# A change to a kernel

A Trainium2 kernel in raw Bass. Each change is traced through the code before it is run; then its result is given, and at the end why.

## The kernel

This version passes the check below. Parts that the changes do not touch are left out, as marked.

~~~python
from contextlib import ExitStack
import concourse.bass as bass
from concourse import mybir
F32 = mybir.dt.float32
F32R = mybir.dt.float32r
I32 = mybir.dt.int32
ALU = mybir.AluOpType
ACT = mybir.ActivationFunctionType
AX_X = mybir.AxisListType.X
P = 128
B, S, DM = 16, 64, 512
TOK = B * S
NT = TOK // P
KT = DM // P
NKV, G, HD = 8, 4, 128
# ... lines 16 to 22 left out
E_, R_ = 8, 16
GC = E_ * R_ + E_ + 2
# ... lines 25 to 36 left out
def schedule(rms, project, attend, last=True):
    split = [("WS", c) for c in range(G)]
    if not project:
        ev = [("WP", 7), ("T", 0)] if rms else [("T", 0), ("WP", 7)]
# ... lines 41 to 44 left out
    ev = [("U", 0), ("WP", 7), ("U", 1)] + split + [("U", 2), ("T", 0), ("U", 3)]
# ... lines 46 to 57 left out
    return ev if attend else [e for e in ev if e[0] not in ("WS", "T", "PV", "WO", "WP")]
# ... lines 59 to 70 left out
def program(nc, a):
    with ExitStack() as ctx:
# ... lines 73 to 76 left out
        X = keep("X", [P, NT * DM])
        xTh = keep("xTh", [P, KT, TOK], F32R)
        xTl = keep("xTl", [P, KT, TOK], F32R)
        cTh = keep("cTh", [P, KT, TOK], F32R)
        cTl = keep("cTl", [P, KT, TOK], F32R)
        ident = keep("ident", [P, P])
# ... lines 83 to 89 left out
        pb = [ctx.enter_context(nc.psum_tensor(f"pb{i}", [P, 512], F32)) for i in range(8)]
        xT, cT = (xTh, xTl), (cTh, cTl)
        with ExitStack() as sa:
            def sb(name, shape, dt=F32):
                return sa.enter_context(nc.sbuf_tensor(name, shape, dt))
# ... lines 95 to 126 left out
            def sb(name, shape, dt=F32):
                return sx.enter_context(nc.sbuf_tensor(name, shape, dt))
# ... lines 129 to 168 left out
            def sb(name, shape, dt=F32):
                return sf.enter_context(nc.sbuf_tensor(name, shape, dt))
# ... lines 171 to 179 left out
            f_c = sb("f_c", [P, 2, TOK])
        with ExitStack() as sg:
            def sb(name, shape, dt=F32):
                return sg.enter_context(nc.sbuf_tensor(name, shape, dt))
            NGW = KT * DM + KT * GC + DM
            g_raw = sb("g_raw", [P, NGW])
            g_h = sb("g_h", [P, NGW], F32R)
# ... lines 187 to 193 stand in the diff
            g_rec = sb("g_rec", [P, 2, NT])
            g_ad = sb("g_ad", [P, NT, E_])
            g_w = sb("g_w", [P, NT, E_])
            g_wn = sb("g_wn", [P, NT, E_])
# ... lines 198 to 205 stand in the diff
        def mm3(out, w, x, start, stop):
            (w_hi, w_lo), (x_hi, x_lo) = w, x
            nc.tensor.matmul(out, w_hi, x_hi, start=start, stop=False)
            nc.tensor.matmul(out, w_hi, x_lo, start=False, stop=False)
            return nc.tensor.matmul(out, w_lo, x_hi, start=False, stop=stop)
        def xtile(t):
            return X[:, t * DM:(t + 1) * DM] if isinstance(t, int) else X[:, bass.ds(t * DM, DM)]
# ... lines 213 to 220 left out
        ln_bn = sem("ln_bn")
# ... lines 222 to 227 left out
        xt_ready = sem("xt_ready")
        LN_NORMS = {"attn0": 0, "xattn0": 1, "ffn0": 2, "attn1": 3, "xattn1": 4, "ffn1": 5}
        XT_NORMS = {"xattn0": 0, "ffn0": 1, "attn1": 2, "xattn1": 3}
# ... lines 231 to 254 left out
        ld_w = [sem(f"ld_w{c}") for c in range(6)]
        ld_o = [sem(f"ld_o{c}") for c in range(4)]
        ld_b = sem("ld_b")
        xs = {n: sem("x_" + n) for n in (
            "w0", "w1", "w2", "wsp", "wos", "woc", "u", "u_out", "bm", "bc", "zero", "cin", "ctin0", "ctin1", "xhi", "xsp", "chi",
            "csp", "k", "kmax", "kneg", "kexp", "kt", "ekt", "g", "gt", "m", "krz", "mr", "q", "qmax", "qsub", "qexp",
            "qsum", "qrec", "qn", "qt", "qcp", "out", "oc", "osq", "var", "sd", "rd", "y", "r", "xcp")}
# ... lines 262 to 268 stand in the diff
                    "attn1": (A["x_added"], 128), "xattn1": (A["x_added"], 192)}[name]
        def dve_norm_stats(dve, name, t, src):
            n = 8 * LN_NORMS[name]
            nc.vector.bn_stats(st6[:, t, :], src).then_inc(ln_bn, 1)
            dve.wait_ge(ln_bn, n + t + 1)
            nc.vector.bn_aggr(mv[:, t, :], st6[:, t, :]).then_inc(ln_ag, 1)
            dve.wait_ge(ln_ag, n + t + 1)
            nc.vector.tensor_scalar(var_eps[:, t:t + 1], mv[:, t, 1:2], EPS, None, ALU.add).then_inc(ln_stat, 1)
        def pool_norm_root(pool, name, t):
            n = 8 * LN_NORMS[name]
# ... lines 279 to 281 left out
        def dve_normalise(dve, name, t, src, dst):
            dve.wait_ge(ln_rstd, 8 * LN_NORMS[name] + t + 1)
            nc.vector.tensor_scalar(dst, src, mv[:, t, 0:1], rstd[:, t:t + 1],
                                    ALU.subtract, ALU.mult).then_inc(ln_done, 1)
        def pe_transpose_tile(pe, name, t, bank, free):
            n = 8 * XT_NORMS[name]
            pe.wait_ge(ln_done, 8 * LN_NORMS[name] + t + 1)
            wait(pe, *free) if t < 2 else pe.wait_ge(xt_ready, n + t - 1)
            for k in range(KT):
                last = nc.tensor.transpose(bank[:, k * P:(k + 1) * P], X[:, t * DM + k * P:t * DM + (k + 1) * P],
                                           ident[:, :])
            last.then_inc(xt_done, 1)
        def act_transpose_tile(act, name, t, bank):
            n = 8 * XT_NORMS[name]
            act.wait_ge(xt_done, n + t + 1)
            nc.scalar.activation(xTh[:, :, t * P:(t + 1) * P], bank[:, :].rearrange("p (k n) -> p k n", k=KT),
                                 ACT.Copy).then_inc(xt_hi, 1)
        def dve_transpose_tile(dve, name, t, bank):
            n = 8 * XT_NORMS[name]
            dve.wait_ge(xt_hi, n + t + 1)
            nc.vector.tensor_tensor(xTl[:, :, t * P:(t + 1) * P], bank[:, :].rearrange("p (k n) -> p k n", k=KT),
                                    f32(xTh[:, :, t * P:(t + 1) * P]), ALU.subtract).then_inc(xt_ready, 1)
        class Stage:
# ... lines 305 to 310 left out
            def unit_read(self, i, u):
                if u < 0:
                    i, u = i - 1, u + 12
                if not self.rms:
                    return self.at("proj_free", 12 * i + u + 1)
                if u < 4:
                    return A["kv_free"], 4 * i + u + 1
                return A["q_free"], 8 * i + u - 3
# ... lines 319 to 331 left out
        stages = [
            Stage("attn0", 0, False, None, a["a0_in"], a["a0_out"], a["causal"], False, HD ** -0.5),
            Stage("attn1", 1, False, "ffn0", a["a1_in"], a["a1_out"], a["alibi"], True, HD ** -0.5),
            Stage("xattn1", 2, True, "attn1", a["a2_in"], a["a2_out"], a["mask"], False, 1.0),
# ... lines 336 to 338 left out
        def input_quarter(n):
            half, k = n // 2, 2 * (n % 2)
            cols = slice(half * HALF, (half + 1) * HALF)
# ... lines 342 to 346 left out
        def sp_attention(sp, st):
# ... lines 348 to 363 left out
            if st.name == "attn0":
# ... lines 365 to 370 left out
                sp.dma_start(ident[:, :], a["ident"]).then_inc(const_in, 16)
# ... lines 372 to 376 left out
            for c in range(2 if st.name == "attn0" else 0, 5):
                load_w(0, c, c)
            if st.name == "attn0":
# ... lines 380 to 405 left out
        def pe_attention(pe, st):
            def unit(i, u):
# ... lines 408 to 411 left out
                if not (isinstance(i, int) and i == 0 and u < 2):
                    wait(pe, *st.unit_read(i, u - 2))
                bank = pb[u % 2]
                w = lambda k: (wh[:, c, k, :], wl[:, c, k, :])
                if kind != "kv":
                    cols = slice(n * HALF, (n + 1) * HALF)
                    for k in range(KT):
                        if st.name == "attn0" and isinstance(i, int) and u < 2 and k % 2 == 0:
                            pe.wait_ge(x0_ready, 2 * u + k // 2 + 1)
                        last = mm3(bank[:, :], w(k), (xTh[:, k, cols], xTl[:, k, cols]), k == 0, k == KT - 1)
                else:
                    for m in range(2):
                        t = 2 * n + m
                        for k in range(KT):
                            last = mm3(bank[:, 2 * m * HD:2 * (m + 1) * HD],
# ... lines 427 to 429 left out
            def scores(i, j):
                g, n = j // 2, j % 2
                u = (4 if st.rms else 2) + j
                wait(pe, *st.unit_read(i, u))
# ... lines 434 to 452 left out
            def transpose_k(i, n):
# ... lines 454 to 458 left out
                for m in range(4):
                    last = nc.tensor.transpose(pb[7][:, m * P:(m + 1) * P], kst[:, 4 * n + m, :], ident[:, :])
                last.then_inc(A["kt_done"], 1)
            def transpose_v(i, n):
                if st.name == "attn0" and isinstance(i, int) and i == 0:
# ... lines 464 to 466 left out
                for m in range(4):
                    last = nc.tensor.transpose(pb[7][:, m * P:(m + 1) * P], vst[:, 4 * n + m, :], ident[:, :])
                last.then_inc(A["vt_done"], 1)
            def transpose_probs(i, t):
                st.need(pe, "p_ready", 8 * i + t + 1)
                st.need(pe, "pt_ready", 8 * i + t)
                for g in range(G):
                    last = nc.tensor.transpose(pb[4][:, g * P:(g + 1) * P], probs[:, t, g, :], ident[:, :])
                last.then_inc(A["t_done"], 1)
            def probs_v(i, t):
# ... lines 477 to 479 left out
                mm3(pb[5][:, :], (vh[:, t, :], vl[:, t, :]), (pth[:, :], ptl[:, :]), True,
                    True).then_inc(A["pv_done"], 1)
            def project_out(i, t):
                st.need(pe, "o_ready", 8 * i + t + 1)
                st.need(pe, "x_added", 8 * i + t)
                for g in range(G):
                    if t == 0:
                        st.need(pe, "wo_ready", 4 * i + g + 1)
                    last = mm3(pb[6][:, :], (oth[:, t % 2, g * P:(g + 1) * P], otl[:, t % 2, g * P:(g + 1) * P]),
# ... lines 489 to 510 left out
            if st.name != "attn0":
                pe.wait_ge(const_set, 2)
                pe.wait_ge(xt_ready, 8 * (2 if st.name == "attn1" else 3))
            if st.rms:
                pe.wait_ge(fs["c"], 4)
            run(0, schedule(st.rms, True, False))
            run(1, schedule(st.rms, True, True, False))
            with pe.Fori(2, NKV) as i:
                run(i, schedule(st.rms, True, True))
            i = NKV
            for kind, t in schedule(st.rms, False, True):
                run(i, [(kind, t)])
                if st.name == "attn0" and (kind, t) == ("WO", 4):
# ... lines 524 to 532 stand in the diff
                if kind == "kv":
                    for m in range(2):
                        st.need(act, "k_ss", 8 * i + 2 * n + m)
                        wait(act, *st.unit_read(i, u))
                        st.need(act, "k_ms", 4 * (i - 1) + n + 1)
                        nc.scalar.activation(junk[:, :], kst[:, 2 * n + m, :], ACT.Square,
                                             accum_out=kss[:, 2 * n + m:2 * n + m + 1]).then_inc(A["k_ss"], 1)
                    return
# ... lines 541 to 545 left out
                cols = slice(n * HALF, (n + 1) * HALF)
# ... lines 547 to 552 left out
                nc.scalar.activation(dst, pb[u % 2][:, :],
                                     ACT.Copy).then_inc(A["q_free" if st.rms else "proj_free"], 1)
            def k_scale(i, n):
                st.need(act, "kt_done", 2 * i + n + 1)
                st.need(act, "kf_ready", 1)
                nc.scalar.activation(k_sb[:, n * HALF:(n + 1) * HALF], pb[7][:, :], ACT.Copy,
                                     scale=kfac[:, 0:1]).then_inc(A["kt_ready"], 1)
            def v_high(i, n):
                st.need(act, "vt_done", 2 * i + n + 1)
                nc.scalar.activation(vh[:, 4 * n:4 * n + 4, :], pb[7][:, :].rearrange("p (t d) -> p t d", t=4),
                                     ACT.Copy).then_inc(A["v_hi"], 1)
# ... lines 564 to 567 left out
            def run(i, events):
                for kind, n in events:
# ... lines 570 to 577 left out
                    elif kind == "T":
                        st.need(act, "t_done", 8 * (i - 1) + n + 1)
                        nc.scalar.activation(pth[:, :], pb[4][:, :], ACT.Copy).then_inc(A["pt_hi"], 1)
                    elif kind == "PV":
                        st.need(act, "pv_done", 8 * (i - 1) + n + 1)
                        nc.scalar.activation(oth[:, n % 2, :], pb[5][:, :], ACT.Copy).then_inc(A["o_hi"], 1)
                    elif kind == "WS":
                        if n == 0:
                            st.need(act, "wo_done", 8 * (i - 1))
                        act.wait_ge(ld_o[n], 16 * (NKV * st.index + i))
                        nc.scalar.activation(woh[:, n, :], raw[:, n, :], ACT.Copy).then_inc(A["wo_hi"], 1)
            if st.before:
                act.wait_ge(*stage_end(st.before))
            run(0, later(schedule(st.rms, True, False), ("SC",), 1))
            run(1, later(schedule(st.rms, True, True, False), ("SC",), 1))
            with act.Fori(2, NKV) as i:
                run(i, later(schedule(st.rms, True, True), ("SC",), 1))
            for kind, t in schedule(st.rms, False, True):
                run(NKV, [(kind, t)])
                if st.name == "attn0" and (kind, t) in (("WO", 3), ("WO", 5)):
# ... lines 598 to 606 stand in the diff
                bank = pb[u % 2]
                if kind == "kv":
                    st.need(dve, "proj_done", 12 * i + u + 1)
                    st.need(dve, "v_ready", 2 * (i - 1) + n // 2 + 1)
                    kv = bank[:, :].rearrange("p (t c d) -> p t c d", t=2, c=2)
                    nc.vector.tensor_copy(kst[:, 2 * n:2 * n + 2, :], kv[:, :, 0, :])
                    nc.vector.tensor_copy(vst[:, 2 * n:2 * n + 2, :], kv[:, :, 1, :]).then_inc(A["kv_free"], 1)
            def k_mean_square(i, n):
                st.need(dve, "k_ss", 8 * i + 2 * n + 2)
                nc.vector.tensor_scalar(kms[:, 2 * n:2 * n + 2], kss[:, 2 * n:2 * n + 2], 1.0 / HD, EPS,
                                        ALU.mult, ALU.add).then_inc(A["k_ms"], 1)
# ... lines 618 to 623 left out
            def v_low(i, n):
                st.need(dve, "v_hi", 2 * i + n + 1)
                nc.vector.tensor_tensor(vl[:, 4 * n:4 * n + 4, :], pb[7][:, :].rearrange("p (t d) -> p t d", t=4),
                                        f32(vh[:, 4 * n:4 * n + 4, :]), ALU.subtract).then_inc(A["v_ready"], 1)
            def q_mean_square(i, j):
# ... lines 629 to 631 left out
                nc.vector.tensor_scalar(qms[:, 4 * n:4 * n + 4, g], pb[7][:, 0:4], 1.0 / HD, EPS,
                                        ALU.mult, ALU.add).then_inc(A["ss_out"], 1)
            def scores(i, j):
# ... lines 635 to 646 left out
                for h in range(2):
                    p0, p1 = 64 * h, 64 * h + 64
                    if st.rms:
                        last = nc.vector.tensor_tensor(
                            dst[p0:p1], bank[p0:p1, :, p0:p1],
                            hn(rq, g, n)[p0:p1].rearrange("p (t o) -> p t o", o=1).to_broadcast([64, 4, S]), ALU.mult)
                    else:
                        last = nc.vector.scalar_tensor_tensor(
                            dst[p0:p1], bank[p0:p1, :, p0:p1], st.scale, b[p0:p1].to_broadcast([64, 4, S]),
                            ALU.mult, ALU.add)
                last.then_inc(A["s_out"], 1)
                st.need(dve, "s_out", 8 * i + j + 1)
                if st.rms:
                    nc.vector.tensor_tensor(dst, dst, b.to_broadcast([P, 4, S]), ALU.add).then_inc(A["s_msk"], 1)
                    st.need(dve, "s_msk", 8 * i + j + 1)
                nc.vector.tensor_reduce(hn(smax, g, n), dst, AX_X, ALU.max).then_inc(A["s_max"], 1)
                st.need(dve, "s_max", 8 * i + j + 1)
                nc.vector.tensor_tensor(
                    dst, dst, hn(smax, g, n).rearrange("p (t o) -> p t o", o=1).to_broadcast([P, 4, S]),
                    ALU.subtract).then_inc(A["s_sub"], 1)
            def sums(i, j):
                g, n = j // 2, j % 2
                st.need(dve, "exp_done", 8 * i + j + 1)
                nc.vector.tensor_reduce(hn(ssum, g, n), hn(sc_sb, g, n), AX_X, ALU.add).then_inc(A["s_sum"], 1)
# ... lines 671 to 673 left out
                nc.vector.tensor_tensor(
                    hn(rs2, g, n), hn(rs, g, n).rearrange("p (t o) -> p t o", o=1).to_broadcast([P, 4, 2]),
                    own_half[:, :].rearrange("p (o c) -> p o c", o=1).to_broadcast([P, 4, 2]),
                    ALU.mult).then_inc(A["s_rec"], 1)
            def run(i, events):
                for kind, n in events:
# ... lines 680 to 693 left out
                    elif kind == "T":
                        st.need(dve, "pt_hi", 8 * (i - 1) + n + 1)
                        nc.vector.tensor_tensor(ptl[:, :], pb[4][:, :], f32(pth[:, :]),
                                                ALU.subtract).then_inc(A["pt_ready"], 1)
                    elif kind == "PV":
                        st.need(dve, "o_hi", 8 * (i - 1) + n + 1)
                        nc.vector.tensor_tensor(otl[:, n % 2, :], pb[5][:, :], f32(oth[:, n % 2, :]),
                                                ALU.subtract).then_inc(A["o_ready"], 1)
                    elif kind in ("WO", "WP"):
                        done = 8 * (i - (1 if kind == "WO" else 2)) + n + 1
                        st.need(dve, "wo_done", done)
                        nc.vector.tensor_tensor(xtile(n), pb[6][:, :], xtile(n), ALU.add).then_inc(A["x_added"], 1)
                    elif kind == "WS":
                        st.need(dve, "wo_hi", 4 * (i - 1) + n + 1)
                        nc.vector.tensor_tensor(wol[:, n, :], raw[:, n, :], f32(woh[:, n, :]),
                                                ALU.subtract).then_inc(A["wo_ready"], 1)
            def order(project, attend, last=True):
                ev = schedule(st.rms, project, attend, last)
                both = []
                for e in ev:
# ... lines 714 to 730 left out
            with dve.Fori(2, NKV) as i:
                run(i, order(True, True))
            for kind, t in schedule(st.rms, False, True):
                run(NKV, [(kind, t)])
                if st.name == "attn0" and (kind, t) in (("WO", 2), ("WO", 5)):
                    dve_xattn_setup(dve, int(t == 5))
                if kind == "WO":
                    st.need(dve, "x_added", 56 + t + 1)
                    dve_norm_stats(dve, st.name, t, xtile(t))
                    if t >= 1:
# ... lines 741 to 750 stand in the diff
                pool.wait_ge(ld_w[c], 16 * (NKV * st.index + i + 1))
                st.need(pool, "proj_done", 12 * (i - 1) + st.last_unit_of(c) + 1)
                src = raw[:, slot, :]
                hi, lo = (w[:, c].rearrange("p k n -> p (k n)") for w in (wh, wl))
                carry_waits(pool, pool_passed)
                nc.gpsimd.tensor_scalar(hi, src, 1.0, 0.0, ALU.mult, ALU.add).then_inc(A["w_hi"], 1)
                st.need(pool, "w_hi", 6 * i + c + 1)
                nc.gpsimd.tensor_tensor(lo, src, f32(hi), ALU.subtract).then_inc(A["w_ready"], 1)
            def split_v(i, n):
                st.need(pool, "kv_free", 4 * i + 2 * n + 2)
                st.need(pool, "pv_done", 8 * (i - 1) + 4 * n + 4)
                hi, lo, src = vh[:, 4 * n:4 * n + 4, :], vl[:, 4 * n:4 * n + 4, :], vst[:, 4 * n:4 * n + 4, :]
                carry_waits(pool, pool_passed)
                nc.gpsimd.tensor_scalar(hi, src, 1.0, 0.0, ALU.mult, ALU.add).then_inc(A["v_hi"], 1)
                st.need(pool, "v_hi", 2 * i + n + 1)
                nc.gpsimd.tensor_tensor(lo, src, f32(hi), ALU.subtract).then_inc(A["v_ready"], 1)
            def normalise(i, t):
                st.need(pool, "s_rec", 8 * i + (7 if t < 4 else 8))
                st.need(pool, "t_done", 8 * (i - 1) + t + 1)
                nc.gpsimd.tensor_tensor(
                    probs[:, t, :, :].rearrange("p g (c s) -> p g c s", c=2),
                    sc_sb[:, t, :, :].rearrange("p g (o s) -> p g o s", o=1).to_broadcast([P, G, 2, S]),
                    rs2[:, t, :, :].rearrange("p g (c o) -> p g c o", o=1).to_broadcast([P, G, 2, S]),
# ... lines 774 to 818 left out
            with pool.Fori(1, NKV - 1) as i:
                step(i, True)
            step(NKV - 1, False)
            if st.name == "xattn1":
                pool_split_ffn1(pool, 0)
                pool_split_ffn1(pool, 1)
            for t in range(NT):
                pool_norm_root(pool, st.name, t)
                if st.name == "attn0" and t == 3:
                    pool_xattn_setup(pool)
                if st.name == "attn0" and t == 5:
                    context_low(pool, 0)
                    first_input_low(pool)
                if st.name == "xattn1" and t + 2 < len(G_PARTS):
                    pool_split_ffn1(pool, t + 2)
        XB = dict(k=(pb[0], pb[7]), q=(pb[1], pb[2]), kt=pb[3], qt=pb[4], gm=pb[5], out=pb[6])
        def sp_xattn(sp):
# ... lines 836 to 841 left out
            def load(p):
# ... lines 843 to 845 left out
                if isinstance(p, int):
                    sp.wait_ge(*stage_end("attn0"))
# ... lines 848 to 855 left out
        def x_steps(new, mid, old):
            ev = [("QS", 7, 1), ("XL", 0, 0), ("OUT", 0, 1), ("KT", 7, 1), ("K", 0, 0), ("Q", 0, 0), ("QT", 6, 1)]
            ev += [("K", 1, 0), ("Q", 1, 0), ("QS", 0, 0), ("KT", 0, 0), ("QT", 7, 1), ("Y", 0, 2)]
            ev += [("K", 2, 0), ("Q", 2, 0), ("QS", 1, 0), ("KT", 1, 0), ("G", 1, 1), ("QT", 0, 0)]
            ev += [("XN", 0, 2)]
            ev += [("K", 3, 0), ("Q", 3, 0), ("QS", 2, 0), ("KT", 2, 0), ("QT", 1, 0), ("M", 1, 1)]
            ev += [("K", 4, 0), ("Q", 4, 0), ("QS", 3, 0), ("OUT", 1, 1), ("XT", 0, 2), ("KT", 3, 0), ("QT", 2, 0)]
            ev += [("OC", 0, 1), ("K", 5, 0), ("Q", 5, 0), ("QS", 4, 0), ("KT", 4, 0), ("QT", 3, 0), ("G", 0, 0)]
            ev += [("K", 6, 0), ("Q", 6, 0), ("QS", 5, 0), ("KT", 5, 0), ("QT", 4, 0), ("M", 0, 0)]
            ev += [("K", 7, 0), ("Q", 7, 0), ("QS", 6, 0), ("SP", 0, -1), ("KT", 6, 0), ("QT", 5, 0), ("VAR", 0, 1)]
# ... lines 866 to 888 left out
        def pe_xattn(pe):
            pe.wait_ge(xs["wsp"], 1)
            pe.wait_ge(xs["u_out"], 1)
            def run(p, events):
                for kind, u, age in events:
# ... lines 894 to 924 left out
                    elif kind == "G":
                        wait(pe, xs["ekt"], 8 * q + 4 * u + 4)
                        wait(pe, xs[f"ctin{u}"], 16 * (q + 1))
                        if u == 0:
                            wait(pe, xt_ready, p - 1)
# ... lines 930 to 950 left out
                    elif kind == "VAR":
                        wait(pe, xs["osq"], q + 1)
                        wait(pe, xt_ready, p - 1)
# ... lines 954 to 971 left out
        def act_xattn_setup(act, part):
            if part == 0:
                act.wait_ge(xs["w0"], 16)
                nc.scalar.activation(x_wh[:, :, :], x_wraw[:, :, :], ACT.Copy).then_inc(xs["chi"], 1)
# ... lines 976 to 983 left out
            nc.scalar.activation(x_ch[:, :], x_craw[:, :], ACT.Copy).then_inc(xs["chi"], 1)
            act.wait_ge(ln_done, 1)
            nc.scalar.activation(x_xh[:, :], xtile(0), ACT.Copy).then_inc(xs["xhi"], 1)
        def act_xattn(act):
            act.wait_ge(xs["bc"], 1)
            def split_high(q):
                wait(act, xs["cin"], 16 * (q + 1))
                wait(act, xs["k"], 8 * q)
                nc.scalar.activation(x_ch[:, :], x_craw[:, :], ACT.Copy).then_inc(xs["chi"], 1)
                wait(act, xs["q"], 8 * q)
                nc.scalar.activation(x_xh[:, :], xtile(q), ACT.Copy).then_inc(xs["xhi"], 1)
            def run(p, events):
                for kind, u, age in events:
# ... lines 997 to 1009 left out
                    elif kind == "KT":
                        wait(act, xs["kt"], 8 * q + u + 1)
                        wait(act, xs["g"], 2 * (q - 1) + b + 1)
                        nc.scalar.activation(x_ekT[:, b, :, s * P:(s + 1) * P],
                                             XB["kt"][:, :].rearrange("p (n d) -> p n d", n=4),
                                             ACT.Copy).then_inc(xs["ekt"], 1)
                    elif kind == "QT":
                        wait(act, xs["qt"], 8 * q + u + 1)
                        wait(act, xs["out"], 2 * (q - 1) + b + 1)
                        nc.scalar.activation(x_q[:, b, :, s * P:(s + 1) * P],
                                             XB["qt"][:, :].rearrange("p (h n) -> p h n", h=4),
                                             ACT.Copy).then_inc(xs["qcp"], 1)
                    elif kind == "G":
                        wait(act, xs["g"], 2 * q + u + 1)
                        nc.scalar.activation(x_gt[0:64, u, :], XB["gm"][0:64, :], ACT.Copy).then_inc(xs["gt"], 1)
# ... lines 1025 to 1039 left out
                    elif kind == "XT":
# ... lines 1041 to 1043 left out
                        nc.scalar.activation(xTh[:, :, cols], XB["gm"][:, :].rearrange("p (k n) -> p k n", k=KT),
                                             ACT.Copy).then_inc(xt_hi, 1)
                        wait(act, ln_done, 8 + q + 1)
                        nc.scalar.activation(xtile(q), x_xn[:, :], ACT.Copy).then_inc(xs["xcp"], 1)
# ... lines 1048 to 1058 left out
        def dve_xattn_setup(dve, part):
            if part == 0:
                dve.wait_ge(xs["w1"], 32)
                nc.vector.tensor_reduce(x_wos[:, :], x_wo[:, :, :], AX_X, ALU.add).then_inc(xs["wos"], 1)
                nc.vector.memset(x_eps[:, :], EPS)
                dve.wait_ge(xs["wos"], 1)
                nc.vector.scalar_tensor_tensor(
                    x_woc[:, :, :], x_wos[:, :].rearrange("p (k o) -> p k o", o=1).to_broadcast([P, 4, S]), -1.0 / S,
                    x_wo[:, :, :], ALU.mult, ALU.add).then_inc(xs["woc"], 1)
                return
            dve.wait_ge(xs["bm"], 1)
            nc.vector.tensor_tensor(x_bc[:, :], x_bg[:, 0:1], pb[2][:, 0:1], ALU.subtract).then_inc(xs["bc"], 1)
        def dve_xattn(dve):
            def run(p, events):
                for kind, u, age in events:
                    b, s = u // 4, u % 4
                    q = p - age
                    if kind == "XL":
                        wait(dve, xs["xhi"], q + 1)
                        nc.vector.tensor_tensor(x_xl[:, :], xtile(q), f32(x_xh[:, :]),
                                                ALU.subtract).then_inc(xs["xsp"], 1)
# ... lines 1080 to 1087 left out
                    elif kind == "Q":
                        bank = XB["q"][u % 2][:, :].rearrange("p (h d) -> p h d", h=XH)
                        wait(dve, xs["q"], 8 * q + u + 1)
                        nc.vector.tensor_reduce(x_qmx[:, s, :], bank, AX_X, ALU.max).then_inc(xs["qmax"], 1)
                        wait(dve, xs["qmax"], 8 * q + u + 1)
                        wait(dve, xs["qn"], 8 * q + u - 3)
                        nc.vector.tensor_tensor(
                            x_e[:, s, :].rearrange("p (h d) -> p h d", h=XH), bank,
                            x_qmx[:, s, :].rearrange("p (h o) -> p h o", o=1).to_broadcast([P, XH, XD]),
                            ALU.subtract).then_inc(xs["qsub"], 1)
                    elif kind == "QS":
                        wait(dve, xs["qexp"], 8 * q + u + 1)
                        nc.vector.tensor_reduce(x_qs[:, s, :], x_e[:, s, :].rearrange("p (h d) -> p h d", h=XH), AX_X,
                                                ALU.add).then_inc(xs["qsum"], 1)
# ... lines 1102 to 1107 left out
                    elif kind == "M":
# ... lines 1109 to 1114 left out
                        for h in range(2):
                            r = slice(64 * h, 64 * h + 64)
                            last = nc.vector.scalar_tensor_tensor(
# ... lines 1118 to 1121 left out
                    elif kind == "Y":
# ... lines 1123 to 1126 left out
                        nc.vector.tensor_tensor(x_r[:, :], x_y[:, :], xtile(q), ALU.add).then_inc(xs["r"], 1)
                        wait(dve, xs["r"], q + 1)
                        nc.vector.bn_stats(st6[:, 0, :], x_r[:, :]).then_inc(ln_bn, 1)
                        dve.wait_ge(ln_bn, 8 + q + 1)
# ... lines 1131 to 1133 left out
                        nc.vector.tensor_scalar(var_eps[:, 0:1], mv[:, 0, 1:2], EPS, None,
                                                ALU.add).then_inc(ln_stat, 1)
                    elif kind == "XN":
                        dve.wait_ge(ln_rstd, 8 + q + 1)
                        nc.vector.tensor_scalar(x_xn[:, :], x_r[:, :], mv[:, 0, 0:1], rstd[:, 0:1],
                                                ALU.subtract, ALU.mult).then_inc(ln_done, 1)
                    elif kind == "XT":
# ... lines 1141 to 1143 left out
                        nc.vector.tensor_tensor(xTl[:, :, cols], XB["gm"][:, :].rearrange("p (k n) -> p k n", k=KT),
                                                f32(xTh[:, :, cols]), ALU.subtract).then_inc(xt_ready, 1)
# ... lines 1146 to 1155 left out
        def pool_xattn_setup(pool):
            pool.wait_ge(xs["chi"], 1)
            nc.gpsimd.tensor_tensor(x_wl[:, :, :], x_wraw[:, :, :], f32(x_wh[:, :, :]),
                                    ALU.subtract).then_inc(xs["wsp"], 1)
        def context_low(pool, q):
            wait(pool, xs["chi"], q + 2)
            nc.gpsimd.tensor_tensor(x_cl[:, :], x_craw[:, :], f32(x_ch[:, :]), ALU.subtract).then_inc(xs["csp"], 1)
        def first_input_low(pool):
            pool.wait_ge(xs["xhi"], 1)
            nc.gpsimd.tensor_tensor(x_xl[:, :], xtile(0), f32(x_xh[:, :]), ALU.subtract).then_inc(xs["xsp"], 1)
        def pool_xattn(pool):
            pool.wait_ge(*stage_end("attn0"))
# ... lines 1168 to 1218 left out
        def pe_ffn0(pe, first_half):
            def step(i, units):
# ... lines 1221 to 1233 left out
                for t in range(NT):
                    wait(pe, fs["w"], 3 * i + 3)
                    wait(pe, fs["i"], 4 * i + (2 if t < 4 else 4))
                    wait(pe, fs["add"], 8 * i + t - 1)
# ... lines 1238 to 1246 left out
            pe.wait_ge(xt_ready, 8)
# ... lines 1248 to 1252 left out
        def high_weight(act, i, c):
# ... lines 1254 to 1258 left out
            nc.scalar.activation(f_wh[:, c, :], f_w[:, c, :], ACT.Copy).then_inc(fs["whi"], 1)
        def act_ffn0(act):
# ... lines 1261 to 1264 left out
            def high_hidden(i, u):
# ... lines 1266 to 1268 left out
                nc.scalar.activation(f_ih[:, m, n * HALF:(n + 1) * HALF], f_it[:, u % 2, :],
                                     ACT.Copy).then_inc(fs["ihi"], 1)
# ... lines 1271 to 1285 left out
            for t in range(NT):
                act_transpose_tile(act, "ffn0", t, pb[t % 2])
# ... lines 1288 to 1291 left out
        def dve_ffn0(dve):
# ... lines 1293 to 1297 left out
            def step(i, more, last):
# ... lines 1299 to 1304 left out
                for t in range(NT):
# ... lines 1306 to 1308 left out
                    wait(dve, fs["add"], 8 * (i - 1) + t + 1)
                    nc.vector.tensor_tensor(xtile(t), pb[4 + t % 2][:, :], xtile(t), ALU.add).then_inc(fs["add"], 1)
                    if last:
                        wait(dve, fs["add"], 8 * i + t + 1)
                        dve_norm_stats(dve, "ffn0", t, xtile(t))
                        if t >= 1:
                            dve_normalise(dve, "ffn0", t - 1, xtile(t - 1), xtile(t - 1))
# ... lines 1316 to 1320 left out
            dve_normalise(dve, "ffn0", NT - 1, xtile(NT - 1), xtile(NT - 1))
            for t in range(NT):
                dve_transpose_tile(dve, "ffn0", t, pb[t % 2])
        def low_weight(pool, i, c):
            wait(pool, fs["whi"], 3 * i + c + 1)
            nc.gpsimd.tensor_tensor(f_wl[:, c, :], f_w[:, c, :], f32(f_wh[:, c, :]),
                                    ALU.subtract).then_inc(fs["w"], 1)
        def pool_ffn0(pool):
            def low_hidden(i, u):
                n, m = u // 2, u % 2
                cols = slice(n * HALF, (n + 1) * HALF)
                wait(pool, fs["ihi"], 4 * i + u + 1)
                nc.gpsimd.tensor_tensor(f_il[:, m, cols], f_it[:, u % 2, :], f32(f_ih[:, m, cols]),
                                        ALU.subtract).then_inc(fs["i"], 1)
            def split_context(h):
                pool.wait_ge(fs["cin"], 16 * (h + 1))
                for m in range(2):
                    k = 2 * h + m
                    carry_waits(pool, pool_passed)
                    nc.gpsimd.tensor_scalar(cTh[:, k, :], f_c[:, m, :], 1.0, 0.0, ALU.mult,
                                            ALU.add).then_inc(fs["chi"], 1)
                    pool.wait_ge(fs["chi"], k + 1)
                    nc.gpsimd.tensor_tensor(cTl[:, k, :], f_c[:, m, :], f32(cTh[:, k, :]),
                                            ALU.subtract).then_inc(fs["c"], 1)
# ... lines 1345 to 1362 left out
        G_PARTS = [slice(KT * DM, KT * DM + KT * GC), slice(KT * DM + KT * GC, None)] + \
            [slice(k * DM, (k + 1) * DM) for k in range(KT)]
        def g_part(tile, k, what):
            if what == "base":
                return tile[:, k * DM:(k + 1) * DM]
            if what == "gate":
                return tile[:, KT * DM + k * GC:KT * DM + k * GC + 2 * P]
            return tile[:, KT * DM + KT * GC:]
        def sp_ffn1(sp):
            sp.wait_ge(A["sc_done"], 192)
            sp.dma_start(g_raw[:, KT * DM:KT * DM + KT * GC], a["g_gate"]).then_inc(gs["in0"], 16)
            sp.dma_start(g_raw[:, KT * DM + KT * GC:], a["g_b"]).then_inc(gs["in1"], 16)
            sp.dma_start(g_raw[:, 0:KT * DM], a["g_base"]).then_inc(gs["in2"], 16)
            sp.wait_ge(A["wo_ready"], 96)
            sp.dma_start(g_bb[:, :], a["g_bbase"].to_broadcast([P, DM])).then_inc(gs["in3"], 16)
            sp.dma_start(g_bt[:, :], a["g_bthr"].to_broadcast([P, 1])).then_inc(gs["in3"], 16)
            for t in range(NT):
                sp.wait_ge(ln_done, 8 * LN_NORMS["ffn1"] + t + 1)
# ... lines 1381 to 1383 left out
        def pool_split_ffn1(pool, n):
            cols = G_PARTS[n]
            pool.wait_ge(gs["in0"] if n == 0 else gs["in1"] if n == 1 else gs["in2"], 16)
            nc.gpsimd.tensor_scalar(g_h[:, cols], g_raw[:, cols], 1.0, 0.0, ALU.mult, ALU.add).then_inc(gs["hi"], 1)
            pool.wait_ge(gs["hi"], n + 1)
            nc.gpsimd.tensor_tensor(g_l[:, cols], g_raw[:, cols], f32(g_h[:, cols]),
                                    ALU.subtract).then_inc(gs["w"], 1)
        def pool_ffn1(pool):
            pool.wait_ge(gs["in3"], 32)
            for t in range(NT):
                pool.wait_ge(xt_done, 24 + t + 1)
                nc.gpsimd.tensor_tensor(xtile(t), xtile(t), g_bb[:, :], ALU.add).then_inc(gs["xb"], 1)
# ... lines 1396 to 1402 stand in the diff
                count[0] += 1
                dve.wait_ge(gs["ch"], count[0])
# ... lines 1405 to 1415 stand in the diff
                link(nc.vector.tensor_reduce(g_sum[:, 0, :], g_e[:, :, 0:E_], AX_X, ALU.add))
                link(nc.vector.reciprocal(g_rec[:, :, :], g_sum[:, :, :]))
                link(nc.vector.tensor_tensor(g_ad[:, :, :], g_e[:, :, 0:E_], spread(g_rec[:, 0, :], E_), ALU.mult))
                link(nc.vector.scalar_tensor_tensor(g_w[:, :, :], spread(g_rec[:, 1, :], E_), -0.125,
                                                    g_ad[:, :, :], ALU.mult, ALU.add))
                link(nc.vector.tensor_scalar(g_w[:, :, :], g_w[:, :, :], 0.0, None, ALU.max))
                link(nc.vector.tensor_reduce(g_ws[:, 0, :], g_w[:, :, :], AX_X, ALU.add))
                link(nc.vector.tensor_scalar(g_ws[:, 1, :], g_ws[:, 0, :], 0.0, None, ALU.is_equal))
# ... lines 1424 to 1513 stand in the diff
            sp_attention(sp, stages[0])
            sp_xattn(sp)
            sp_ffn0(sp)
            sp_attention(sp, stages[1])
            sp_attention(sp, stages[2])
            sp_ffn1(sp)
        @block.tensor
# ... lines 1521 to 1528 left out
        def _(act):
            for n in range(4):
                act.wait_ge(xr_in[n], 16)
                nc.scalar.activation(input_split(xTh, n), input_quarter(n)[0], ACT.Copy).then_inc(x0_hi, 1)
# ... lines 1533 to 1539 left out
        def _(dve):
            for n in range(4):
                dve.wait_ge(x0_hi, n + 1)
                nc.vector.tensor_tensor(input_split(xTl, n), input_quarter(n)[0], f32(input_split(xTh, n)),
                                        ALU.subtract).then_inc(x0_ready, 1)
# ... lines 1545 to 1561 left out
def kernel(**inputs):
# ... lines 1563 to 1568 left out
    def chunks(wq, wk, wv, order):
        q = col(wq).reshape(P, KT, NKV, G, HD).transpose(2, 3, 0, 1, 4)
        k = col(wk).reshape(P, KT, NKV, 1, HD).transpose(2, 3, 0, 1, 4)
        w = col(wv).reshape(P, KT, NKV, 1, HD).transpose(2, 3, 0, 1, 4)
        parts = {"q": q, "k": k, "v": w}
        return np.concatenate([parts[o] for o in order], axis=1).reshape(NKV, 6, P, KT * HD)
    def outs(wo):
        return wo.T.reshape(NKV, G, HD, DM)
# ... lines 1577 to 1579 left out
    nq = NKV * G * HD
# ... lines 1581 to 1596 left out
    slopes = ((2.0 ** (-8.0 / (NKV * G))) ** np.arange(1, NKV * G + 1, dtype=np.float32)).astype(np.float32)
    root = np.sqrt(np.maximum(rel, 0).astype(np.float32))
    alibi = np.where(rel[None] >= 0, -slopes[:, None, None] * root[None], np.float32(NEG)).astype(np.float32)
    alibi = alibi.reshape(NKV, G, P, S).transpose(0, 2, 1, 3).reshape(NKV, P, G * S)
    blk = np.kron(np.eye(2), np.full((S, S), 1.0 / S)).astype(np.float32)
    gate = np.concatenate([v["L1_ffn_A_w"].reshape(E_ * R_, DM), v["L1_ffn_W_gate"], v["L1_ffn_W_thr"][None],
                           np.zeros((1, DM), np.float32)], axis=0)
    up = v["L1_ffn_B_w"].transpose(0, 2, 1).reshape(E_ * R_, DM)
    data = {
# ... lines 1606 to 1610 left out
        "ident": np.eye(P, dtype=np.float32),
# ... lines 1612 to 1617 left out
        "a1_in": chunks(wqkv[:nq], wqkv[nq:nq + NKV * HD], wqkv[nq + NKV * HD:], "kqv"),
# ... lines 1619 to 1628 left out
        "g_gate": col(gate).reshape(P, KT * GC),
# ... lines 1630 to 1643 left out
~~~

## The check

Each version is built for the chip and then run in the instruction-level simulator with its race detector on. The run must end, and the outputs must be finite and agree with the reference within bounds. A version can fail by a data race, a semaphore race, a deadlock, NaN or inf, wrong values, a read of memory that it has not written, or a refusal by the build. The simulator fills memory that was never written with NaN and refuses most reads of bytes that still belong to an earlier tile. The race detector takes semaphore waits and drains, with what follows from them, as order. Queue order serves between TensorE's matmuls and transposes, except in the row-tile case below; on another engine it does not order a compute instruction's write after an earlier compute instruction's read, whatever the distance. It also counts as data races, when nothing orders them, two engines on one PSUM bank and 32-partition quadrant, reads included; two matmuls from different row tiles of one tiling mode into one bank and quadrant; and two Pool instructions in which different Q7 cores both read or both write the same 16 partitions, the cores being counted from each operand's start partition. A wait on an engine's compute instruction covers its earlier compute instructions. Most reads of SBUF or PSUM bytes last written under another tensor's name are refused, padding included.

## Change 1, to the kernel above

~~~diff
--- before.py
+++ after.py
@@ -187,7 +187,8 @@
             g_l = sb("g_l", [P, NGW], F32R)
             g_bb = sb("g_bb", [P, DM])
             g_bt = sb("g_bt", [P, 1])
-            g_hid = sb("g_hid", [P, NT, GC])
+            g_hid = sb("g_hid", [P, NT, E_ * R_])
+            g_lg = sb("g_lg", [P, NT, E_ + 2])
             g_mx = sb("g_mx", [P, NT])
             g_e = sb("g_e", [P, NT, E_ + 2])
             g_sum = sb("g_sum", [P, 2, NT])
@@ -198,8 +199,8 @@
             g_ws = sb("g_ws", [P, 2, NT])
             g_wr = sb("g_wr", [P, NT])
             g_z = sb("g_z", [P, NT, P])
-            g_zh = sb("g_zh", [P, 2, P], F32R)
-            g_zl = sb("g_zl", [P, 2, P], F32R)
+            g_zh = sb("g_zh", [P, NT, P], F32R)
+            g_zl = sb("g_zl", [P, NT, P], F32R)
             g_o = sb("g_o", [P, 4, DM])
         def f32(ap):
             return ap.bitcast(F32)
@@ -262,7 +263,7 @@
         fs = {n: sem("f_" + n) for n in (
             "in0", "in1", "in2", "dq", "whi", "w", "gu", "sg", "it", "ihi", "i", "dn", "add", "cin", "chi", "c")}
         gs = {n: sem("g_" + n) for n in (
-            "in0", "in1", "in2", "in3", "hi", "w", "p1", "ev", "ch", "exp", "z", "zt", "zhi", "zr", "p2", "res", "xb",
+            "in0", "in1", "in2", "in3", "hi", "w", "p1", "ev", "hd", "ch", "exp", "z", "zt", "zhi", "zr", "p2", "res", "xb",
             "out0", "out1", "out2", "out3")}
         def stage_end(name):
             return {"attn0": (A["x_added"], 64), "xattn0": (xs["xcp"], 8), "ffn0": (fs["add"], NF * NT),
@@ -524,9 +525,17 @@
                     pe_xattn_setup(pe)
                 if kind == "WO" and t >= 2 and st.name != "attn0":
                     pe_transpose_tile(pe, st.name, t - 2, pb[t % 2], st.unit_read(NKV, -1))
+            if st.name == "xattn1":
+                pe.wait_ge(gs["w"], 2)
+                for t in range(2):
+                    pe_gate(pe, t)
             if st.name != "attn0":
-                for t in (NT - 2, NT - 1):
-                    pe_transpose_tile(pe, st.name, t, pb[t % 2], st.unit_read(NKV, -1))
+                pe_transpose_tile(pe, st.name, NT - 2, pb[0], st.unit_read(NKV, -1))
+            if st.name == "xattn1":
+                for t in range(2, 4):
+                    pe_gate(pe, t)
+            if st.name != "attn0":
+                pe_transpose_tile(pe, st.name, NT - 1, pb[1], st.unit_read(NKV, -1))
         def act_attention(act, st):
             def unit(i, u):
                 kind, g, n = st.units[u]
@@ -598,9 +607,16 @@
                     act_xattn_setup(act, int(t == 5))
                 if kind == "WO" and t >= 2 and st.name != "attn0":
                     act_transpose_tile(act, st.name, t - 2, pb[t % 2])
+            if st.name == "xattn1":
+                for t in range(2):
+                    act_hidden(act, t)
             if st.name != "attn0":
-                for t in (NT - 2, NT - 1):
-                    act_transpose_tile(act, st.name, t, pb[t % 2])
+                act_transpose_tile(act, st.name, NT - 2, pb[0])
+            if st.name == "xattn1":
+                for t in range(2, 4):
+                    act_hidden(act, t)
+            if st.name != "attn0":
+                act_transpose_tile(act, st.name, NT - 1, pb[1])
         def dve_attention(dve, st):
             def unit(i, u):
                 kind, g, n = st.units[u]
@@ -741,10 +757,18 @@
                         dve_normalise(dve, st.name, t - 1, xtile(t - 1), xtile(t - 1))
                 if kind == "WO" and t >= 2 and st.name != "attn0":
                     dve_transpose_tile(dve, st.name, t - 2, pb[t % 2])
+            if st.name == "xattn1":
+                dve_logits(dve, 0)
             dve_normalise(dve, st.name, NT - 1, xtile(NT - 1), xtile(NT - 1))
+            if st.name == "xattn1":
+                dve_logits(dve, 1)
             if st.name != "attn0":
-                for t in (NT - 2, NT - 1):
-                    dve_transpose_tile(dve, st.name, t, pb[t % 2])
+                dve_transpose_tile(dve, st.name, NT - 2, pb[0])
+            if st.name == "xattn1":
+                for t in range(2, 4):
+                    dve_logits(dve, t)
+            if st.name != "attn0":
+                dve_transpose_tile(dve, st.name, NT - 1, pb[1])
         def pool_attention(pool, st):
             def split_chunk(i, c):
                 slot = c if c < 5 else 4
@@ -1396,7 +1420,6 @@
             for t in range(NT):
                 pool_norm_root(pool, "ffn1", t)
         def dve_ffn1(dve):
-            NG = E_ * R_
             count = [0]
             def link(ins):
                 ins.then_inc(gs["ch"], 1)
@@ -1405,11 +1428,11 @@
             def spread(per_tile, n):
                 return per_tile.rearrange("p (t o) -> p t o", o=1).to_broadcast([P, NT, n])
             def route():
-                link(nc.vector.tensor_reduce(g_mx[:, :], g_hid[:, :, NG:NG + E_], AX_X, ALU.max))
+                link(nc.vector.tensor_reduce(g_mx[:, :], g_lg[:, :, 0:E_], AX_X, ALU.max))
                 dve.wait_ge(gs["in3"], 32)
-                nc.vector.tensor_scalar(g_e[:, :, E_:E_ + 2], g_hid[:, :, NG + E_:NG + E_ + 2], g_bt[:, 0:1], -1.0,
+                nc.vector.tensor_scalar(g_e[:, :, E_:E_ + 2], g_lg[:, :, E_:E_ + 2], g_bt[:, 0:1], -1.0,
                                         ALU.add, ALU.mult)
-                nc.vector.tensor_tensor(g_e[:, :, 0:E_], g_hid[:, :, NG:NG + E_], spread(g_mx[:, :], E_),
+                nc.vector.tensor_tensor(g_e[:, :, 0:E_], g_lg[:, :, 0:E_], spread(g_mx[:, :], E_),
                                         ALU.subtract).then_inc(gs["res"], 1)
                 dve.wait_ge(gs["exp"], 1)
                 nc.vector.tensor_scalar(g_sum[:, 1, :], g_e[:, :, E_], 1.0, None, ALU.add)
@@ -1424,90 +1447,104 @@
                 link(nc.vector.tensor_tensor(g_ws[:, 0, :], g_ws[:, 0, :], g_ws[:, 1, :], ALU.add))
                 link(nc.vector.reciprocal(g_wr[:, :], g_ws[:, 0, :]))
                 link(nc.vector.tensor_tensor(g_wn[:, :, :], g_w[:, :, :], spread(g_wr[:, :], E_), ALU.mult))
-            def weigh(t):
+            def weigh(n):
+                rows = slice(4 * n, 4 * n + 4)
+                dve.wait_ge(gs["hd"], 4 * n + 4)
                 nc.vector.scalar_tensor_tensor(
-                    g_z[:, t, :].rearrange("p (e r) -> p e r", e=E_),
-                    g_hid[:, t, 0:NG].rearrange("p (e r) -> p e r", e=E_), 2.0,
-                    g_wn[:, t, :].rearrange("p (e o) -> p e o", o=1).to_broadcast([P, E_, R_]),
+                    g_z[:, rows, :].rearrange("p t (e r) -> p (t e) r", e=E_),
+                    g_hid[:, rows, :].rearrange("p t (e r) -> p (t e) r", e=E_), 2.0,
+                    g_wn[:, rows, :].rearrange("p t (e o) -> p (t e) o", o=1).to_broadcast([P, 4 * E_, R_]),
                     ALU.mult, ALU.mult).then_inc(gs["z"], 1)
-            def low_z(t):
-                dve.wait_ge(gs["zhi"], t + 1)
-                nc.vector.tensor_tensor(g_zl[:, t % 2, :], pb[6 + t % 2][:, 0:P], f32(g_zh[:, t % 2, :]),
-                                        ALU.subtract).then_inc(gs["zr"], 1)
+            def low_z(n):
+                dve.wait_ge(gs["zhi"], n + 1)
+                nc.vector.tensor_tensor(g_zl[:, 4 * n:4 * n + 4, :], pb[6 + n][:, :].rearrange("p (t n) -> p t n", t=4),
+                                        f32(g_zh[:, 4 * n:4 * n + 4, :]), ALU.subtract).then_inc(gs["zr"], 1)
             def finish(t):
                 dve.wait_ge(gs["p2"], t + 1)
                 dve.wait_ge(gs["xb"], t + 1)
-                link(nc.vector.tensor_tensor(xtile(t), pb[t % 6][:, :], xtile(t), ALU.add))
+                link(nc.vector.tensor_tensor(xtile(t), pb[t][:, :], xtile(t), ALU.add))
                 dve_norm_stats(dve, "ffn1", t, xtile(t))
             def emit(t):
                 if t >= 4:
                     dve.wait_ge(gs[f"out{t % 4}"], 16 * (t // 4))
                 dve_normalise(dve, "ffn1", t, xtile(t), g_o[:, t % 4, :])
-            for t in range(NT):
-                dve.wait_ge(gs["p1"], t + 1)
-                nc.vector.tensor_copy(g_hid[:, t, :], pb[6 + t % 2][:, 0:GC]).then_inc(gs["ev"], 1)
+            for t in range(4, NT):
+                dve_logits(dve, t)
             dve.wait_ge(gs["ev"], NT)
             route()
-            for t in range(NT):
-                weigh(t)
+            weigh(0)
+            weigh(1)
             low_z(0)
             low_z(1)
             for t in range(NT):
                 finish(t)
-                if t + 2 < NT:
-                    low_z(t + 2)
                 if t >= 1:
                     emit(t - 1)
             emit(NT - 1)
+        GATE = (pb[2], pb[4])
+        def dve_logits(dve, t):
+            dve.wait_ge(gs["p1"], t + 1)
+            nc.vector.tensor_copy(g_lg[:, t, :], GATE[t % 2][:, E_ * R_:GC]
+                                  ).then_inc(gs["ev"], 1)
+        def act_hidden(act, t):
+            act.wait_ge(gs["ev"], t + 1)
+            nc.scalar.activation(g_hid[:, t, :], GATE[t % 2][:, 0:E_ * R_], ACT.Copy).then_inc(gs["hd"], 1)
+        def pe_gate(pe, t):
+            h = slice(t * P, (t + 1) * P)
+            pe.wait_ge(xt_ready, 24 + t + 1)
+            if t >= 2:
+                pe.wait_ge(gs["hd"], t - 1)
+            for k in range(KT):
+                last = mm3(GATE[t % 2][:, 0:2 * P], (xTh[:, k, h], xTl[:, k, h]),
+                           (g_part(g_h, k, "gate"), g_part(g_l, k, "gate")), k == 0, k == KT - 1)
+            last.then_inc(gs["p1"], 1)
         def pe_ffn1(pe):
-            def first(t):
-                h = slice(t * P, (t + 1) * P)
-                pe.wait_ge(xt_ready, 24 + t + 1)
-                if t >= 2:
-                    pe.wait_ge(gs["ev"], t - 1)
-                for k in range(KT):
-                    last = mm3(pb[6 + t % 2][:, 0:2 * P], (xTh[:, k, h], xTl[:, k, h]),
-                               (g_part(g_h, k, "gate"), g_part(g_l, k, "gate")), k == 0, k == KT - 1)
-                last.then_inc(gs["p1"], 1)
             def base(t):
                 h = slice(t * P, (t + 1) * P)
+                if t == 0:
+                    pe.wait_ge(xt_ready, 24 + NT)
+                if t == 2:
+                    pe.wait_ge(gs["hd"], NT)
                 if t >= 6:
-                    pe.wait_ge(ln_bn, 8 * LN_NORMS["ffn1"] + t - 5)
+                    pe.wait_ge(gs["zr"], t - 5)
                 for k in range(KT):
-                    mm3(pb[t % 6][:, :], (xTh[:, k, h], xTl[:, k, h]),
+                    mm3(pb[t][:, :], (xTh[:, k, h], xTl[:, k, h]),
                         (g_part(g_h, k, "base"), g_part(g_l, k, "base")), k == 0, False)
-            def transpose(t):
-                pe.wait_ge(gs["z"], t + 1)
-                if t >= 2:
-                    pe.wait_ge(gs["zr"], t - 1)
-                nc.tensor.transpose(pb[6 + t % 2][:, 0:P], g_z[:, t, :], ident[:, :]).then_inc(gs["zt"], 1)
+            def transpose(n):
+                pe.wait_ge(gs["z"], n + 1)
+                for m in range(4):
+                    last = nc.tensor.transpose(pb[6 + n][:, m * P:(m + 1) * P], g_z[:, 4 * n + m, :], ident[:, :])
+                last.then_inc(gs["zt"], 1)
             def experts(t):
-                pe.wait_ge(gs["zr"], t + 1)
-                mm3(pb[t % 6][:, :], (g_zh[:, t % 2, :], g_zl[:, t % 2, :]),
+                pe.wait_ge(gs["zr"], t // 4 + 1)
+                mm3(pb[t][:, :], (g_zh[:, t, :], g_zl[:, t, :]),
                     (g_part(g_h, 0, "up"), g_part(g_l, 0, "up")), False, True).then_inc(gs["p2"], 1)
             pe.wait_ge(A["x_added"], 192)
-            pe.wait_ge(gs["w"], 2)
-            for t in range(NT):
-                first(t)
+            for t in range(4, NT):
+                pe_gate(pe, t)
             pe.wait_ge(gs["w"], len(G_PARTS))
-            for t in range(6):
+            for t in range(3):
                 base(t)
             transpose(0)
+            base(3)
             transpose(1)
-            for t in range(NT):
+            for t in range(3):
                 experts(t)
-                if t + 2 < NT:
-                    transpose(t + 2)
-                if 2 <= t < 4:
-                    base(t + 4)
+            base(4)
+            experts(3)
+            experts(4)
+            for t in range(5, NT):
+                base(t)
+                experts(t)
         def act_ffn1(act):
+            for t in range(4, NT):
+                act_hidden(act, t)
             act.wait_ge(gs["res"], 1)
             nc.scalar.activation(g_e[:, :, :], g_e[:, :, :], ACT.Exp).then_inc(gs["exp"], 1)
-            for t in range(NT):
-                act.wait_ge(gs["zt"], t + 1)
-                if t >= 2:
-                    act.wait_ge(gs["p2"], t - 1)
-                nc.scalar.activation(g_zh[:, t % 2, :], pb[6 + t % 2][:, 0:P], ACT.Copy).then_inc(gs["zhi"], 1)
+            for n in range(2):
+                act.wait_ge(gs["zt"], n + 1)
+                nc.scalar.activation(g_zh[:, 4 * n:4 * n + 4, :], pb[6 + n][:, :].rearrange("p (t n) -> p t n", t=4),
+                                     ACT.Copy).then_inc(gs["zhi"], 1)
         block = ctx.enter_context(nc.Block())
         @block.sync
         def _(sp):
~~~

### Trace

1. Hunks in order.
   - Buffers: `g_hid` becomes [P,8,128], new `g_lg` is [P,8,10], and `g_zh`/`g_zl` grow from 2 to 8 rows.
   - New semaphore `gs["hd"]`.
   - PE tail of xattn1: `pe_gate` 0,1, transpose tile 6, gates 2,3, transpose tile 7.
   - ACT tail: `act_hidden` 0,1, tile 6, hidden 2,3, tile 7.
   - DVE tail: `dve_logits(0)`, normalise 7, logits 1, tile 6, logits 2,3, tile 7.
   - `route` reads `g_lg`. `weigh` and `low_z` work on groups of four tiles.
   - `finish` reads `pb[t]`; `GATE = (pb[2], pb[4])`. `pe_ffn1` is reordered with eight base banks, and `act_ffn1` takes hidden 4..7 and two wide copies.

2. Space and offsets. The old `g_hid` was 8·138·4 = 4416 B; the new pair is 4096 + 320 = 4416 B. `g_zh` and `g_zl` add 2·3072 = 6144 B. The group totals about 65.6 KB, beside about 82 KB of the printed kept tensors, against the roughly 208 KiB that the Trainium skill's SBUF page calls usable per partition. Attention's own tensors visible here (`wh`, `wl`, `woh`, `wol`, `raw`, `kst`, `vst`, `vh`, `vl`) already come to about that size. The growth is small.

3. Does the xattn1 tail deadlock? PE first needs `gs["w"]` ≥ 2. Pool runs `pool_split_ffn1(pool, 0)` and `(pool, 1)` before its norm roots, and these depend only on DMAs issued after `sc_done` 192. Gate 0 needs `xt_ready` 25, which DVE gives at WO 2; gate 1 needs 26. p1=1 frees logits 0 (ev=1), then hidden 0 (hd=1). Tile 6 needs `ln_done` 39, given by normalise 6 at WO 7, and `xt_ready` 29, given at WO 6. Gate 2 needs hd ≥ 1 and gate 3 needs hd ≥ 2; hidden 1 needs ev 2, from logits 1, which follows normalise 7. Normalise 7 needs only Pool's `ln_rstd` 40. ACT then takes tile 6 (`xt_done` 31), DVE the same, then logits 2,3 and hidden 2,3. Tile 7 needs `ln_done` 40 and `xt_ready` 30. Every wait points to something earlier, so no cycle forms.

4. Are `pb[2]` and `pb[4]` free at gate 0? The last user of `pb[4]` is the probability transpose 7, read by ACT (`pt_hi`) and then by DVE (`pt_ready`). The PV wait lines are left out. In any case WO 7 on PE waits `o_ready` 8·8; the `o_ready` increment comes from DVE's PV event, after its T event in dependence order, and a wait covers the engine's earlier instructions. ACT's read is covered through DVE's `pt_hi` wait. The score banks' writer lines are left out, but scores end in round 7, and p_ready for those probabilities follows `s_rec`, after every DVE score read. Both banks are free.

5. Is the alternation of the gate banks safe? For t=2, `pe.wait_ge(gs["hd"], t - 1)` is hd ≥ 1. Hidden 0 waited ev ≥ 1, so DVE's logits read of `pb[2]` and then ACT's read are both complete. For t=7 it is hd ≥ 6, which is hidden 5 on `pb[4]`. DVE and ACT never read one bank together, because `act.wait_ge(gs["ev"], t + 1)` puts ACT second. The PSUM page of the Trainium skill counts read against read as a collision, and that line prevents it.

6. Do the early writes to `g_hid` and `g_lg` land on attention bytes still in use? Both overlay memory of the closed attention stack, and are now written before the attention function ends. DVE's logits 0 waits p1=1; PE reached that after WO 7, hence after `o_ready` 64 and all p_ready. Late DVE work after `o_ready` 64 is x_added, statistics, normalise and tile transposes, touching `X`, `pb[6]`, the transpose banks, `xTh`, `xTl` and the norm tiles used across stages. Pool's probabilities were consumed by PE transposes; ACT's `oth` is covered by o_hi. ACT's hidden 0 inherits this chain through ev. No attention access remains.

7. Gate operands. For k=3 the gate slice is 2048+414 = 2462 to 2718, crossing 2600 into the `up` part, so parts 0 and 1 must be split: exactly `gs["w"]` ≥ 2. `xTh` and `xTl` of tile t are covered by `xt_ready` 24+t+1, behind `xt_hi`. Output is 256 columns, within one bank. `g_lg` takes columns 128:138, `g_hid` 0:128. All are written under those names before their reads.

8. `route` and `weigh`. `dve.wait_ge(gs["ev"], NT)` covers all logits. Weigh 0 waits hd 4, weigh 1 waits hd 8. The view "p t (e r) -> p (t e) r" has t step 128 = 8·16, so it merges into [P,32,16]; `g_wn` merges to [P,32,1] and broadcasts to [P,32,16]. The `link` after `g_wn` orders its read. Values equal the per-tile form.

9. Bases and the removed `ln_bn` wait. Before, bank `t % 6` was reused after finish; now each tile owns `pb[t]`. Base 0 waits `xt_ready` 32, which frees `pb[0]` and `pb[1]` of tiles 6 and 7. Base 2 waits hd 8, freeing `pb[2]` and `pb[4]`. `pb[3]` and `pb[5]` were released in attention. Base 6 waits zr 1 and base 7 zr 2, after both ACT's and DVE's reads of the transposed z. `pb[6]` is first freed by x_added 192. Each base starts its own bank with start at k=0, and experts accumulate with start False there.

10. PE order in ffn1: gates 4..7, w ≥ 6, bases 0..2, transpose 0, base 3, transpose 1, experts 0..2, base 4, experts 3, 4, then pairs 5, 6, 7. Transposes need z 1 and 2 from DVE, which needs only ev, exp and hd. `low_z(0)` and `low_z(1)` need zhi 1, 2, hence zt 1, 2, both issued before any expert's zr wait. p2 rises in tile order for finish. Does one transpose's bit clear hurt the other three in `pb[6]`? They do not accumulate, and the data stays. No hang and no clash.

11. ACT writes `g_zh[:, 4n:4n+4, :]` from a [P,4,128] view; DVE subtracts the same view after zhi. Rows are never reused, so dropping ACT's old p2 wait costs nothing. Names called early (`pe_gate`, `GATE`, `act_hidden`) are bound before the block bodies run.

12. Weighing. No fault was found on the printed lines. The riskiest new access is the early gate write into `pb[2]`/`pb[4]` with the `g_hid` overlay; the order comes from PE's `st.need(pe, "o_ready", ...)` before the gates and `pe.wait_ge(gs["hd"], t - 1)` between them. The forecast is that the version passes.

Verdict before the run: it passes the check (chance of passing: 86 in 100).

### Result

The version passed the check. It also gave the right result on a Trainium2 chip.

## Why change 1 passed

A near version failed with a data race:

~~~text
PsumBankConflict: PSUM bank conflict (core 0): DVE READ(pb2) and the earlier PE WRITE(pb2) both use PSUM bank 2, partitions 0-31, and nothing orders them: the earlier instruction is PE instruction #10961 and engine DVE is only synchronized with PE instructions through #10949.
Prior Instruction I-6622 :  PE Matmult out=[dt.float32@pb2_set+256:[[512, 128], [1, 256]]] in=[dt.float32r@g_h_set+2462:[[3112, 128], [1, 256]], dt.float32r@xTl_set+3200:[[4096, 128], [1, 128]]] start_tensor_calc=False stop_tensor_calc=True tile_size=(128, 128) tile_position=(0, 0)  update:S[g_p1]++1
[cut]
~~~

From that version to this one:

~~~diff
--- before.py
+++ after.py
@@ -1482,20 +1482,19 @@
                     emit(t - 1)
             emit(NT - 1)
+        GATE = (pb[2], pb[4])
         def dve_logits(dve, t):
             dve.wait_ge(gs["p1"], t + 1)
-            nc.vector.tensor_copy(g_lg[:, t, :], pb[2][:, 2 * P * (t % 2) + E_ * R_:2 * P * (t % 2) + GC]
+            nc.vector.tensor_copy(g_lg[:, t, :], GATE[t % 2][:, E_ * R_:GC]
                                   ).then_inc(gs["ev"], 1)
         def act_hidden(act, t):
-            act.wait_ge(gs["p1"], t + 1)
-            nc.scalar.activation(g_hid[:, t, :], pb[2][:, 2 * P * (t % 2):2 * P * (t % 2) + E_ * R_],
-                                 ACT.Copy).then_inc(gs["hd"], 1)
+            act.wait_ge(gs["ev"], t + 1)
+            nc.scalar.activation(g_hid[:, t, :], GATE[t % 2][:, 0:E_ * R_], ACT.Copy).then_inc(gs["hd"], 1)
         def pe_gate(pe, t):
             h = slice(t * P, (t + 1) * P)
             pe.wait_ge(xt_ready, 24 + t + 1)
             if t >= 2:
-                pe.wait_ge(gs["ev"], t - 1)
                 pe.wait_ge(gs["hd"], t - 1)
             for k in range(KT):
-                last = mm3(pb[2][:, 2 * P * (t % 2):2 * P * (t % 2 + 1)], (xTh[:, k, h], xTl[:, k, h]),
+                last = mm3(GATE[t % 2][:, 0:2 * P], (xTh[:, k, h], xTl[:, k, h]),
                            (g_part(g_h, k, "gate"), g_part(g_l, k, "gate")), k == 0, k == KT - 1)
             last.then_inc(gs["p1"], 1)
@@ -1506,5 +1505,4 @@
                     pe.wait_ge(xt_ready, 24 + NT)
                 if t == 2:
-                    pe.wait_ge(gs["ev"], NT)
                     pe.wait_ge(gs["hd"], NT)
                 if t >= 6:
~~~

The riskiest place is the PSUM bank shared by PE, DVE and ACT around the gate products. Two lines keep it right. `GATE = (pb[2], pb[4])` puts neighbouring tiles in different banks. `act.wait_ge(gs["ev"], t + 1)` makes ACT read only after DVE. PE's `pe.wait_ge(gs["hd"], t - 1)` then covers both readers before a bank is written again.

The near version put both tiles in halves of `pb[2]`. The message names a PE write at `pb2_set+256` with weights at `xTl_set+3200`. That offset is 3·1024 + 128, so this is k = 3 of gate 1. DVE was synchronized through #10949, which is 12 instructions earlier than #10961. One gate holds 4·3 = 12 matmuls, so #10949 is likely the last of gate 0 and the read likely `dve_logits` 0. For t = 1 no wait on `ev` or `hd` applied, so gate 1 could write while logits 0 read.

The deciding rule is bank and quadrant, not bytes: the check's text and the PSUM page of the Trainium skill state it, and the message reports it. Both readers there also waited only on `p1`, an ACT and DVE overlap that this message does not name.

The trace in hindsight. The forecast was right. Step 5 decided it: it followed the alternation of the two banks, the `hd` wait and ACT's place behind `ev`. It did not spell out gate 1 writing beside logits 0, which the bank pair settles. The word "only" in step 10 proved false: before z, `route` also waits `gs["in3"]` ≥ 32, a pair of DMAs, which closes no cycle. The near message confirms the 2462 of step 7. Step 2 compared with attention tensors whose shapes are left out, and step 4 rested on left-out score and PV lines. The pass settles the space, the early overlay of `g_hid` and `g_lg`, and the freedom of `pb[2]` and `pb[4]`.

To carry over. When a matmul stage is moved to run ahead of its readers, check each PSUM bank and quadrant rather than column ranges, and check the first trips, where a wait such as `if t >= 2` does not yet apply. Where two engines evacuate one bank, check that one waits for the other.
